# A change to a kernel

A Trainium2 kernel in raw Bass. Each change is traced through the code before it is run; then its result is given, and at the end why.

## The inputs

From the reference program:

~~~python
kernel_name = 'mk_gnn_ffn_d1_gnn_r32_b0f516'
~~~

The reference program's inputs, by name, type and shape:

~~~text
x: float32 [3125, 256]
src: int32 [53125]
dst: int32 [53125]
L0_gnn_Wq: float32 [256, 256]
L0_gnn_bq: float32 [256]
L0_gnn_Wk: float32 [256, 256]
L0_gnn_bk: float32 [256]
L0_gnn_Wv: float32 [256, 256]
L0_gnn_bv: float32 [256]
L0_gnn_Wskip: float32 [256, 256]
L0_gnn_bskip: float32 [256]
L0_gnn_ln1_g: float32 [256]
L0_gnn_ln1_b: float32 [256]
L0_gnn_W1: float32 [256, 1024]
L0_gnn_b1: float32 [1024]
L0_gnn_W2: float32 [1024, 256]
L0_gnn_b2: float32 [256]
L0_gnn_ln2_g: float32 [256]
L0_gnn_ln2_b: float32 [256]
L0_ffn_Wr: float32 [256, 8]
L0_ffn_br: float32 [8]
L0_ffn_W1: float32 [8, 256, 256]
L0_ffn_b1: float32 [8, 256]
L0_ffn_g1: float32 [8, 256]
L0_ffn_be1: float32 [8, 256]
L0_ffn_m1: float32 [8, 256]
L0_ffn_v1: float32 [8, 256]
L0_ffn_W2: float32 [8, 256, 256]
L0_ffn_b2: float32 [8, 256]
L0_ffn_g2: float32 [8, 256]
L0_ffn_be2: float32 [8, 256]
L0_ffn_m2: float32 [8, 256]
L0_ffn_v2: float32 [8, 256]
L0_ffn_Wo: float32 [8, 256, 256]
L0_ffn_bo: float32 [8, 256]
~~~

## The kernel

This version passes the check below. Parts that the changes do not touch are left out, as marked.

~~~python
from contextlib import ExitStack
import concourse.bass as bass
from concourse import mybir
F32 = mybir.dt.float32
BF16 = mybir.dt.bfloat16
I32 = mybir.dt.int32
ALU = mybir.AluOpType
ACT = mybir.ActivationFunctionType
AX = mybir.AxisListType
P = 128
N, HID, E = 3125, 256, 53125
H, D = 4, 64
# ... lines 13 to 34 stand in the diff
HALF = 313
HALVES = [(0, HALF), (HALF, GN)]
NE = 8
# ... lines 38 to 42 left out
def project(nc, ctx, io, keep):
    c = ExitStack()
    with c:
        def sb(name, shape, dt=F32):
            return c.enter_context(nc.sbuf_tensor(name, shape, dt))
        def pb(name, shape):
            return c.enter_context(nc.psum_tensor(name, shape, F32))
        def sem(name):
            return ctx.enter_context(nc.semaphore(name))
# ... lines 52 to 57 left out
        mv = sb("mv", [BP, NB, 2])
# ... lines 59 to 63 left out
        q32 = sb("q32", [BP, 2, HID])
        r32 = sb("r32", [BP, 2, HID])
# ... lines 66 to 96 stand in the diff
        psT = [pb(f"psT{b}", [P, 512]) for b in range(2)]
# ... lines 98 to 104 stand in the diff
        s_tab, s_tabpe = sem("s_tab"), sem("s_tabpe")
        s_st, s_mv, s_ve, s_rs = sem("s_st"), sem("s_mv"), sem("s_ve"), sem("s_rs")
# ... lines 107 to 109 left out
        ident, iotaF, iotaP, one = keep["ident"], keep["iotaF"], keep["iotaP"], keep["one"]
        ones = keep["ones"]
        q3 = keep["q3"]
        x_v = io["x"].rearrange("(t p) d -> p t d", p=BP)
        kv_v = io["kv"].rearrange("(t p) d -> p t d", p=BP)
        res_v = io["res"].rearrange("(t p) d -> p t d", p=BP)
# ... lines 116 to 132 stand in the diff
                    sp.dma_start(pint[0:TP, g, :], lasts[g * TP - 1:(g + 1) * TP - 1, :]).then_inc(s_ed, 16)
            sp.dma_start(xs[:, :, :], x_v).then_inc(s_x, 16)
# ... lines 135 to 141 left out
            sp.dma_start(rec_v, rec[:, :, :]).then_inc(s_rec, 16)
# ... lines 143 to 145 left out
                sp.dma_start(res_v[:, t, :], resst[:, b, :]).then_inc(s_reso[b], 16)
            with sp.Fori(0, NB - 1, 2) as t:
# ... lines 148 to 154 stand in the diff
                sp.wait_ge(s_kvo[b], 16 * ((NB + 1 - b) // 2))
                sp.wait_ge(s_reso[b], 16 * ((NB + 1 - b) // 2))
        @block.gpsimd
        def _(pool):
# ... lines 159 to 165 stand in the diff
            nc.gpsimd.iota(iof[:, :], pattern=[[1, P]], base=0, channel_multiplier=0).then_inc(s_iota, 1)
            nc.gpsimd.memset(mh[:, :], -0.5).then_inc(s_pad, 1)
            nc.gpsimd.memset(kvst[:, :, HID:VO], 0.0).then_inc(s_pad, 1)
            pool.wait_ge(s_pad, 1)
            pool.wait_ge(s_mv, NB)
            nc.gpsimd.tensor_scalar(ve[:, :], mv[:, :, 1], LN_EPS, None, ALU.add).then_inc(s_ve, 1)
# ... lines 172 to 192 left out
        def _(act):
            def part(t, b):
# ... lines 195 to 215 left out
        @block.tensor
        def _(pe):
# ... lines 218 to 229 stand in the diff
                for k in range(KC):
                    last = nc.tensor.transpose(psT[b][:, k * BP:(k + 1) * BP], xn[:, b, k * P:(k + 1) * P],
                                               ident[0:BP, 0:BP])
                last.then_inc(s_tr, 1)
            def products(t, b, fresh):
# ... lines 235 to 237 left out
                for w, ps in ((wqk, psW[b][0]), (wvs, psW[b][1])):
                    for k in range(KC):
                        last = nc.tensor.matmul(ps[0:BP, :], xnT[:, b, k, :], w[:, k, :], start=(k == 0), stop=(k == KC - 1))
# ... lines 241 to 246 left out
            with pe.Fori(2, NB - 1, 2) as t:
# ... lines 248 to 250 left out
                products(t + 1, 1, False)
            products(NB - 1, 0, False)
# ... lines 253 to 265 stand in the diff
            dve.wait_ge(s_iota, 5)
            nc.vector.tensor_copy(iotaP[:, :], iop[:, :]).then_inc(s_const, 1)
            nc.vector.tensor_copy(iotaF[:, :], iof[:, :]).then_inc(s_const, 1)
# ... lines 269 to 298 stand in the diff
            dve.wait_ge(s_x, 16)
            with dve.Fori(0, NB) as t:
                nc.vector.bn_stats(st[:, t, :], xs[:, t, :]).then_inc(s_st, 1)
            dve.wait_ge(s_st, NB)
            for t in range(NB):
                nc.vector.bn_aggr(mv[:, t, :], st[:, t, :]).then_inc(s_mv, 1)
# ... lines 305 to 336 left out
                norm(t + 3, 1)
            rows(NB - 3, 0, False)
# ... lines 339 to 371 stand in the diff
NV = 20
(T_IN, T_TAIL, T_CARRY, T_HEAD, T_IV, T_OUT, T_FAC) = range(1, 8)
NT = 7
def attend(nc, ctx, io, keep):
    c = ExitStack()
    with c:
        def sb(name, shape, dt=F32):
            return c.enter_context(nc.sbuf_tensor(name, shape, dt))
        def pb(name, shape):
            return c.enter_context(nc.psum_tensor(name, shape, F32))
        def sem(name):
            return ctx.enter_context(nc.semaphore(name))
# ... lines 384 to 397 stand in the diff
        nrow = sb("nrow", [R, P + 1])
        F1 = sb("F1", [R, P])
        F2 = sb("F2", [R, P])
        B1 = sb("B1", [R, P])
        Gm = sb("Gm", [R, P])
# ... lines 403 to 406 left out
        carry = sb("carry", [1, H, W + 1])
        back = sb("back", [1, H, W + 1])
        iv = sb("iv", [1, H, W])
        inh = sb("inh", [1, H, W])
        fd = sb("fd", [1, H])
# ... lines 412 to 425 stand in the diff
        s_mv, s_mp = sem("s_maxv"), sem("s_maxp")
        s_nrow, s_exp, s_fx = sem("s_nrow"), sem("s_exp"), sem("s_fx")
# ... lines 428 to 443 stand in the diff
                if not fresh:
                    sp.wait_ge(s_qe, CP * cc - CP)
                    held(sp, s_turn[0])
                    sp.wait_ge(s_noh, cc - 1)
# ... lines 448 to 455 left out
            sp.wait_ge(s_qe, CP * (C - 1))
            sp.wait_ge(s_noh, C - 1)
            sp.dma_start(ohT[0][:, :], drel_row[0:W * P].partition_broadcast(BP)).then_inc(s_bc[0], 16)
        @block.gpsimd
        def _(pool):
# ... lines 461 to 467 stand in the diff
                        pool.wait_ge(s_alpha, CP * cc - CP)
                        held(pool, s_turn[1])
                        pool.wait_ge(s_mp, NT * (cc - 2) + T_IN)
                        held(pool, s_turn[1])
                    nc.gpsimd.tensor_copy(idx[:, par, :], keep["srcI"][:, bass.ds(W * cc, W)]).then_inc(s_idx, 1)
                    nc.gpsimd.tensor_copy(stc[:, par, :, :], keep["startN"][:, bass.ds(W * cc, W)].unsqueeze(1)
                                          .broadcast_to([P, H, W])).then_inc(s_idx, 1)
# ... lines 475 to 484 stand in the diff
                    ).then_inc(s_kv[j], 16)
            walk(pool, at)
# ... lines 487 to 493 stand in the diff
                if not (fresh and j < CP):
                    if jj == 0 and not (isinstance(m, int) and m >= C):
                        act.wait_ge(s_mp, NT * m + T_IN)
                        nc.scalar.activation(nrow[:, 0:P], psM[0:R, P:2 * P], ACT.Copy).then_inc(s_nrow, 1)
                    if jj == 3 and not (isinstance(m, int) and m >= C):
                        act.wait_ge(s_mv, NV * m + V_DIFF)
# ... lines 500 to 513 stand in the diff
                last.then_inc(s_pv, 1)
            walk(act, at)
# ... lines 516 to 574 stand in the diff
            nc.vector.memset(acc[:, 12:NB, :], 0.0).then_inc(s_set, 1)
            nc.vector.memset(nrow[:, P:P + 1], 0.0).then_inc(s_set, 1)
            nc.vector.memset(tails[:, :, :], NEG).then_inc(s_set, 1)
            nc.vector.memset(heads[:, :, :], NEG).then_inc(s_set, 1)
            dve.wait_ge(s_set, 5)
            def build(half, cc, par):
                dve.wait_ge(s_bc[par], 16 * half + 16)
                nc.vector.tensor_scalar(ohT[par][:, :], ohT[par][:, :], iotaP[0:BP, 0:1], None, ALU.is_equal).then_inc(s_oht, 1)
                dve.wait_ge(s_oht, cc + 1)
# ... lines 584 to 601 stand in the diff
                if staged and jj == 1:
                    dve.wait_ge(s_mp, mp + T_TAIL)
                    nc.vector.tensor_copy(tails[:, :, 1:W + 1], psR[0:1, 0:R].rearrange("p (h w) -> p h w", h=H)).then_inc(s_mv, 1)
                    seen(V_TAIL)
# ... lines 606 to 611 left out
                if staged and jj == 2:
# ... lines 613 to 626 left out
                    nc.vector.tensor_scalar(oh0[:, :], iotaF[0:1, 0:BP], dstR[0:1, bass.ds(W * m, 1)], None,
                                            ALU.is_equal).then_inc(s_mv, 1)
                if staged and jj == 3:
                    dve.wait_ge(s_mp, mp + T_OUT)
                    nc.vector.tensor_tensor(dif[:, :, :], alm[:, :, :], psM[:, 256:256 + R].rearrange("p (h w) -> p h w", h=H),
# ... lines 632 to 643 stand in the diff
                    nc.vector.tensor_tensor_scan(out=F1[:, :], data0=nrow[:, 0:P], data1=psM[0:R, 0:P], initial=NEG,
                                                 op0=ALU.add, op1=ALU.max).then_inc(s_mv, 1)
                if staged and jj == 1:
                    dve.wait_ge(s_mp, mp + T_CARRY)
                    nc.vector.tensor_copy(cin[:, :], psR[0:R, 128:129]).then_inc(s_mv, 1)
# ... lines 649 to 654 left out
                if staged and jj == 2:
                    dve.wait_ge(s_mp, mp + T_IV)
                    nc.vector.tensor_copy(bin_[:, :], psR[0:R, 384:385]).then_inc(s_mv, 1)
                    seen(V_BIN)
                    nc.vector.tensor_tensor_scan(out=Gm[:, ::-1], data0=nrow[:, 1:P + 1][:, ::-1], data1=F2[:, ::-1],
# ... lines 660 to 700 stand in the diff
    c = ExitStack()
    with c:
        def sb(name, shape, dt=F32):
            return c.enter_context(nc.sbuf_tensor(name, shape, dt))
        def pb(name, shape):
            return c.enter_context(nc.psum_tensor(name, shape, F32))
        def sem(name):
            return ctx.enter_context(nc.semaphore(name))
        ident, acc, x1, mv3 = keep["ident"], keep["acc"], keep["x1"], keep["mv3"]
# ... lines 710 to 719 left out
        rec = sb("recden", [BP, NB, H])
# ... lines 721 to 729 left out
        mv = sb("mv1", [BP, GU, 2])
# ... lines 731 to 736 left out
        psT = [pb(f"psT2{b}", [P, 512]) for b in range(2)]
# ... lines 738 to 933 left out
def experts(nc, ctx, io, keep):
    c = ExitStack()
    with c:
        def sb(name, shape, dt=F32):
            return c.enter_context(nc.sbuf_tensor(name, shape, dt))
        def pb(name, shape):
            return c.enter_context(nc.psum_tensor(name, shape, F32))
        def sem(name):
            return ctx.enter_context(nc.semaphore(name))
        ident, x1, mv3 = keep["ident"], keep["x1"], keep["mv3"]
# ... lines 944 to 967 left out
        psT = [pb(f"psT3{b}", [P, 512]) for b in range(2)]
# ... lines 969 to 1035 left out
        def _(pe):
# ... lines 1037 to 1070 left out
            def third(g, e):
                q = jobs.index((2, e))
                pe.wait_ge(s_r, JF * NJ * g + JF * q + JF)
                for u in range(GU):
                    n = GU * (e + 1) + u
                    pe.wait_ge(s_cb, IT * g + n - 1)
                    for k in range(KC):
                        last = nc.tensor.matmul(psO[n % 2][0:BP, 0:HID], h2[:, e % 2, k, u * BP:(u + 1) * BP],
                                                we[2][:, e, k, :], start=(k == 0), stop=(k == KC - 1))
                    last.then_inc(s_l3, 1)
            def group(g, fresh, last_group):
                for q, (layer, e) in enumerate(jobs):
# ... lines 1083 to 1086 left out
                    for n, (m, a, b) in enumerate(parts):
                        if q or not fresh:
                            pe.wait_ge(s_r, JF * NJ * g + JF * (q - 1) + n + 1)
                        for k in range(KC):
                            x = xT[:, k, a:b] if layer == 1 else h1[:, e % 2, k, a:b]
                            last = nc.tensor.matmul(psF[n][:, 0:b - a], we[layer - 1][:, e, k, m * P:(m + 1) * P], x,
# ... lines 1093 to 1107 left out
            for k in range(4):
                last = nc.tensor.transpose(psO[0][:, k * NP:(k + 1) * NP], sc[:, k, :], ident[0:NP, 0:NP])
# ... lines 1110 to 1116 left out
        def _(dve):
            dve.wait_ge(s_rs, 1)
            def normal(g, fresh):
                if not fresh:
                    dve.wait_ge(s_tr, GU * g)
                for u in range(GU):
                    row = x1[:, bass.ds(GU * g + u, 1), :].rearrange("p t d -> p (t d)")
                    last = nc.vector.tensor_scalar(xg[:, u, :], row,
# ... lines 1125 to 1147 left out
            def sums(g, fresh):
                if not fresh:
                    dve.wait_ge(s_out, 16 * g)
                for n in range(IT):
                    u, e = n % GU, n // GU - 1
                    dve.wait_ge(s_l3, IT * g + n + 1)
                    ps = psO[n % 2][0:BP, 0:HID]
# ... lines 1155 to 1184 left out
            sums(G - 1, False)
def build(nc, io):
# ... lines 1187 to 1194 stand in the diff
            keep[name] = stack.enter_context(nc.sbuf_tensor("k_" + name, shape, dt))
        sb(ctx, "ident", [P, P])
        sb(ctx, "iotaF", [P, P])
        sb(ctx, "iotaP", [P, 1])
        sb(ctx, "one", [1, 1])
        sb(ctx, "ones", [P, 1])
        sb(ctx, "acc", [BP, NB, H * HW_])
# ... lines 1202 to 1210 stand in the diff
            project(nc, ctx, io, keep)
            attend(nc, ctx, io, keep)
        with ExitStack() as dense:
            sb(dense, "x1", [BP, NB, HID])
            sb(dense, "mv3", [BP, NB, 2])
            keep["we"] = [dense.enter_context(nc.sbuf_tensor(f"k_we{l}", [P, NE, KC, HID], F32)) for l in range(3)]
# ... lines 1217 to 1227 left out
    arrays, io = {}, {}
# ... lines 1229 to 1231 left out
        io[name] = nc.dram_tensor(f"in_{name}", a.shape, _mybir.dt.from_np(a.dtype), kind="ExternalInput").ap()
# ... lines 1233 to 1236 left out
~~~

## The check

Each version is built for the chip and then run in the instruction-level simulator with its race detector on. The run must end, and the outputs must be finite and agree with the reference within bounds. A version can fail by a data race, a semaphore race, a deadlock, NaN or inf, wrong values, a read of memory that it has not written, or a refusal by the build. The simulator fills memory that was never written with NaN and refuses most reads of bytes that still belong to an earlier tile. The race detector takes semaphore waits and drains, with what follows from them, as order. Queue order serves between TensorE's matmuls and transposes, except in the row-tile case below; on another engine it does not order a compute instruction's write after an earlier compute instruction's read, whatever the distance. It also counts as data races, when nothing orders them, two engines on one PSUM bank and 32-partition quadrant, reads included; two matmuls from different row tiles of one tiling mode into one bank and quadrant; and two Pool instructions in which different Q7 cores both read or both write the same 16 partitions, the cores being counted from each operand's start partition. A wait on an engine's compute instruction covers its earlier compute instructions. Most reads of SBUF or PSUM bytes last written under another tensor's name are refused, padding included.

## Change 1, to the kernel above

~~~diff
--- before.py
+++ after.py
@@ -13,22 +13,25 @@
 FF = 4 * HID
 NB, BP = 25, 125
 KC = HID // P
-TILES = (E + P - 1) // P
-TG, TP = 4, TILES // 4
-STEPS = TILES + NB - 1
-SG, SP_ = 4, STEPS // 4
-W = 20
-C = STEPS // W
-PAIRS = STEPS // 2
-CP = W // 2
-SLOT_PAIRS = 2 * CP
+LT = 2
+TL = LT * P
+TILES = (E + TL - 1) // TL
+TG, TP = 2, TILES // 2
+CP = 9
+C = 26
+STEPS = C * CP
+SG, SP_ = 2, STEPS // 2
+NBX = NB + 1
+W = LT * CP
+RING = 2 * CP
 R = H * W
 KVW = HID + H + HID
 VO = HID + H
 HW_ = D + 1
 NEG = -1.0e30
 FAR = 8192.0
-LAG = 15
+LAG = CP + 5
+NPS = 3
 GU = 5
 G = NB // GU
 GN = GU * BP
@@ -66,31 +69,33 @@
         kvst = sb("kvst", [BP, 2, KVW])
         resst = sb("resst", [BP, 2, HID])
         rest = sb("rest", [BP, 2, HID])
-        dint = sb("dint", [TP, TG, P], I32)
-        sint = sb("sint", [TP, TG, P], I32)
+        dint = sb("dint", [TP, TG, TL], I32)
+        sint = sb("sint", [TP, TG, TL], I32)
         pint = sb("pint", [TP, TG, 1], I32)
         pf = sb("pf", [TP, TG, 1])
-        ne = sb("ne", [TP, TG, P])
-        rec = sb("rec", [TP, TG, 3 * P])
-        io25 = sb("io25", [TP, NB], I32)
-        io25f = sb("io25f", [TP, NB])
-        before = sb("before", [TP, TG, NB])
-        ioS = sb("ioS", [NB, STEPS], I32)
-        ioSf = sb("ioSf", [NB, STEPS])
+        ne = sb("ne", [TP, TG, TL])
+        rec = sb("rec", [TP, TG, 3 * TL])
+        io25 = sb("io25", [TP, NBX], I32)
+        io25f = sb("io25f", [TP, NBX])
+        before = sb("before", [TP, TG, NBX])
+        ioS = sb("ioS", [NBX, STEPS], I32)
+        ioSf = sb("ioSf", [NBX, STEPS])
         ioG = sb("ioG", [SP_, SG], I32)
         ioGf = sb("ioGf", [SP_, SG])
-        first = sb("first", [NB, 1])
-        begun = sb("begun", [NB, STEPS])
+        first = sb("first", [NBX, 1])
+        begun = sb("begun", [NBX, STEPS])
+        tid = sb("tid", [SP_, SG])
         bs = sb("bs", [SP_, SG])
         bm = sb("bm", [SP_, SG])
         tidx = sb("tidx", [SP_, SG], I32)
-        grec = sb("grec", [SP_, SG, 3 * P])
-        drel = sb("drel", [SP_, SG, P])
-        drelb = sb("drelb", [SP_, SG, P], BF16)
-        mins = sb("mins", [SP_, 3, SG])
-        n0row = sb("n0row", [1, STEPS + 1])
-        v1 = sb("v1", [P, STEPS])
-        v2 = sb("v2", [P, STEPS])
+        grec = sb("grec", [SP_, SG, 3 * TL])
+        drel = sb("drel", [SP_, SG, TL])
+        drelb = sb("drelb", [SP_, SG, TL], BF16)
+        mins = sb("mins", [SP_, 3, LT, SG])
+        n0row = sb("n0row", [1, LT * STEPS + 1])
+        pbrow = sb("pbrow", [1, LT * STEPS])
+        v1 = sb("v1", [P, LT * STEPS])
+        v2 = sb("v2", [P, LT * STEPS])
         iop = sb("iop", [P, 1], I32)
         iof = sb("iof", [P, P], I32)
         psW = [[pb(f"psW{b}{k}", [P, 512]) for k in range(2)] for b in range(2)]
@@ -98,7 +103,7 @@
         psX = [pb(f"psX{b}", [P, 512]) for b in range(2)]
         s_x, s_w, s_b = sem("s_x"), sem("s_w"), sem("s_b")
         s_ed, s_rec, s_grec = sem("s_ed"), sem("s_rec"), sem("s_grec")
-        s_drel = sem("s_drel")
+        s_drel, s_tid = sem("s_drel"), sem("s_tid")
         s_kvo = [sem("s_kvo0"), sem("s_kvo1")]
         s_reso = [sem("s_reso0"), sem("s_reso1")]
         s_init, s_iota, s_const = sem("s_init"), sem("s_iota"), sem("s_const")
@@ -116,17 +121,17 @@
         rec_v = io["rec"].rearrange("(g p) d -> p g d", p=TP)
         drel_v = io["drel"].rearrange("(g p) d -> p g d", p=SP_)
         dst, src = io["dst"], io["src"]
-        FULL = 3 * TP * P
-        LAST = (TILES - 1) * P
+        FULL = TP * TL
+        LAST = (TILES - 1) * TL
         block = c.enter_context(nc.Block())
         @block.sync
         def _(sp):
             sp.wait_ge(s_init, 3)
             for t, a in ((dint, dst), (sint, src)):
-                sp.dma_start(t[:, 0:3, :], a[0:FULL].rearrange("(g p l) -> p g l", g=3, p=TP)).then_inc(s_ed, 16)
-                sp.dma_start(t[0:TP - 1, 3, :], a[FULL:LAST].rearrange("(p l) -> p l", l=P)).then_inc(s_ed, 16)
-                sp.dma_start(t[TP - 1:TP, 3, 0:E - LAST], a[LAST:E].rearrange("(p l) -> p l", p=1)).then_inc(s_ed, 16)
-            lasts = dst[0:LAST].rearrange("(t l) -> t l", l=P)[:, P - 1:P]
+                sp.dma_start(t[:, 0, :], a[0:FULL].rearrange("(p l) -> p l", l=TL)).then_inc(s_ed, 16)
+                sp.dma_start(t[0:TP - 1, 1, :], a[FULL:LAST].rearrange("(p l) -> p l", l=TL)).then_inc(s_ed, 16)
+                sp.dma_start(t[TP - 1:TP, 1, 0:E - LAST], a[LAST:E].rearrange("(p l) -> p l", p=1)).then_inc(s_ed, 16)
+            lasts = dst[0:LAST].rearrange("(t l) -> t l", l=TL)[:, TL - 1:TL]
             with nc.allow_non_contiguous_dma(reason="one word per edge tile"):
                 sp.dma_start(pint[1:TP, 0, :], lasts[0:TP - 1, :]).then_inc(s_ed, 16)
                 for g in range(1, TG):
@@ -148,7 +153,7 @@
                 store(t, 0)
                 store(t + 1, 1)
             store(NB - 1, 0)
-            sp.wait_ge(s_tab, 21)
+            sp.wait_ge(s_tab, 18)
             sp.dma_start(drel_v, drelb[:, :, :]).then_inc(s_drel, 16)
             sp.wait_ge(s_drel, 16)
             for b in range(2):
@@ -159,7 +164,7 @@
             nc.gpsimd.memset(dint[:, :, :], int(FAR)).then_inc(s_init, 1)
             nc.gpsimd.memset(sint[:, :, :], 0).then_inc(s_init, 1)
             nc.gpsimd.memset(pint[:, :, :], -1).then_inc(s_init, 1)
-            nc.gpsimd.iota(io25[:, :], pattern=[[BP, NB]], base=0, channel_multiplier=0).then_inc(s_iota, 1)
+            nc.gpsimd.iota(io25[:, :], pattern=[[BP, NBX]], base=0, channel_multiplier=0).then_inc(s_iota, 1)
             nc.gpsimd.iota(ioS[:, :], pattern=[[1, STEPS]], base=0, channel_multiplier=0).then_inc(s_iota, 1)
             nc.gpsimd.iota(ioG[:, :], pattern=[[SP_, SG]], base=0, channel_multiplier=1).then_inc(s_iota, 1)
             nc.gpsimd.iota(iop[:, :], pattern=[[0, 1]], base=0, channel_multiplier=1).then_inc(s_iota, 1)
@@ -218,12 +223,12 @@
             pe.wait_ge(s_const, 4)
             pe.wait_ge(s_tab, 7)
             for g in range(TG):
-                last = nc.tensor.matmul(psX[0][0:NB, 0:1], before[:, g, :], ones[0:TP, 0:1], start=(g == 0), stop=(g == TG - 1))
+                last = nc.tensor.matmul(psX[0][0:NBX, 0:1], before[:, g, :], ones[0:TP, 0:1], start=(g == 0), stop=(g == TG - 1))
             last.then_inc(s_tabpe, 1)
             pe.wait_ge(s_tab, 9)
             for g in range(SG):
-                nc.tensor.matmul(psX[1][0:SP_, g:g + 1], begun[:, g * SP_:(g + 1) * SP_], ones[0:NB, 0:1], start=True, stop=True)
-            nc.tensor.matmul(psX[0][0:1, 0:STEPS], ones[0:NB, 0:1], begun[:, :], start=True, stop=True).then_inc(s_tabpe, 1)
+                nc.tensor.matmul(psX[1][0:SP_, g:g + 1], begun[:, g * SP_:(g + 1) * SP_], ones[0:NBX, 0:1], start=True, stop=True)
+            nc.tensor.matmul(psX[0][0:1, 0:STEPS], ones[0:NBX, 0:1], begun[:, :], start=True, stop=True).then_inc(s_tabpe, 1)
             pe.wait_ge(s_w, 64)
             def rows(t, b):
                 pe.wait_ge(s_xn, t + 1)
@@ -253,13 +258,17 @@
             pe.wait_ge(s_tab, 24)
             pe.wait_ge(s_row, NB)
             for k, ps in ((0, psW[0][0]), (1, psW[0][1]), (2, psW[1][0])):
-                for g in range(SG):
-                    a = drel[:, g, :] if k == 1 else grec[:, g, k * P:(k + 1) * P]
-                    nc.tensor.transpose(ps[:, g * SP_:(g + 1) * SP_], a, ident[0:SP_, 0:SP_])
+                for l in range(LT):
+                    for g in range(SG):
+                        a = drel[:, g, l * P:(l + 1) * P] if k == 1 else grec[:, g, k * TL + l * P:k * TL + (l + 1) * P]
+                        at = l * STEPS + g * SP_
+                        nc.tensor.transpose(ps[:, at:at + SP_], a, ident[0:SP_, 0:SP_])
             for k, ps in ((0, psT[0]), (1, psT[1]), (2, psW[1][1])):
-                for g in range(SG):
-                    last = nc.tensor.matmul(ps[0:1, g * SP_:(g + 1) * SP_], mins[:, k, g:g + 1], ident[0:SP_, 0:SP_],
-                                            start=True, stop=True)
+                for l in range(LT):
+                    for g in range(SG):
+                        at = l * STEPS + g * SP_
+                        last = nc.tensor.matmul(ps[0:1, at:at + SP_], mins[:, k, l, g:g + 1], ident[0:SP_, 0:SP_],
+                                                start=True, stop=True)
             last.then_inc(s_tabpe, 1)
         @block.vector
         def _(dve):
@@ -269,30 +278,32 @@
             nc.vector.memset(ones[:, :], 1.0).then_inc(s_const, 1)
             dve.wait_ge(s_const, 3)
             nc.vector.tensor_scalar(ident[:, :], iotaF[:, :], iotaP[:, 0:1], None, ALU.is_equal).then_inc(s_const, 1)
-            dve.wait_ge(s_ed, 160)
-            nc.vector.tensor_copy(rec[:, :, 0:P], sint[:, :, :]).then_inc(s_tab, 1)
-            nc.vector.tensor_copy(rec[:, :, P:2 * P], dint[:, :, :]).then_inc(s_tab, 1)
+            dve.wait_ge(s_ed, 128)
+            nc.vector.tensor_copy(rec[:, :, 0:TL], sint[:, :, :]).then_inc(s_tab, 1)
+            nc.vector.tensor_copy(rec[:, :, TL:2 * TL], dint[:, :, :]).then_inc(s_tab, 1)
             nc.vector.tensor_copy(pf[:, :, :], pint[:, :, :]).then_inc(s_tab, 1)
             dve.wait_ge(s_tab, 3)
-            nc.vector.tensor_tensor(ne[:, :, 1:P], rec[:, :, P + 1:2 * P], rec[:, :, P:2 * P - 1], ALU.not_equal).then_inc(s_tab, 1)
-            nc.vector.tensor_tensor(ne[:, :, 0:1], rec[:, :, P:P + 1], pf[:, :, :], ALU.not_equal).then_inc(s_tab, 1)
+            nc.vector.tensor_tensor(ne[:, :, 1:TL], rec[:, :, TL + 1:2 * TL], rec[:, :, TL:2 * TL - 1], ALU.not_equal).then_inc(s_tab, 1)
+            nc.vector.tensor_tensor(ne[:, :, 0:1], rec[:, :, TL:TL + 1], pf[:, :, :], ALU.not_equal).then_inc(s_tab, 1)
             dve.wait_ge(s_tab, 5)
-            nc.vector.tensor_scalar(rec[:, :, 2 * P:3 * P], ne[:, :, :], NEG, None, ALU.mult).then_inc(s_tab, 1)
+            nc.vector.tensor_scalar(rec[:, :, 2 * TL:3 * TL], ne[:, :, :], NEG, None, ALU.mult).then_inc(s_tab, 1)
             nc.vector.tensor_copy(io25f[:, :], io25[:, :]).then_inc(s_const, 1)
             nc.vector.tensor_copy(ioSf[:, :], ioS[:, :]).then_inc(s_const, 1)
             nc.vector.tensor_copy(ioGf[:, :], ioG[:, :]).then_inc(s_const, 1)
             dve.wait_ge(s_const, 7)
-            nc.vector.tensor_tensor(before[:, :, :], io25f[:, :].unsqueeze(1).broadcast_to([TP, TG, NB]),
-                                    rec[:, :, 2 * P - 1:2 * P].broadcast_to([TP, TG, NB]), ALU.is_gt).then_inc(s_tab, 1)
+            nc.vector.tensor_tensor(before[:, :, :], io25f[:, :].unsqueeze(1).broadcast_to([TP, TG, NBX]),
+                                    rec[:, :, 2 * TL - 1:2 * TL].broadcast_to([TP, TG, NBX]), ALU.is_gt).then_inc(s_tab, 1)
             dve.wait_ge(s_tabpe, 1)
-            nc.vector.tensor_tensor(first[:, :], psX[0][0:NB, 0:1], iotaP[0:NB, :], ALU.add).then_inc(s_tab, 1)
+            nc.vector.tensor_tensor(first[:, :], psX[0][0:NBX, 0:1], iotaP[0:NBX, :], ALU.add).then_inc(s_tab, 1)
             dve.wait_ge(s_tab, 8)
             nc.vector.tensor_scalar(begun[:, :], ioSf[:, :], first[:, 0:1], None, ALU.is_ge).then_inc(s_tab, 1)
             dve.wait_ge(s_tabpe, 2)
             nc.vector.tensor_scalar(bs[:, :], psX[1][0:SP_, 0:SG], -1.0, None, ALU.add).then_inc(s_tab, 1)
-            nc.vector.tensor_scalar(keep["brow"][:, :], psX[0][0:1, 0:STEPS], -1.0, None, ALU.add).then_inc(s_tab, 1)
+            nc.vector.tensor_scalar(keep["brow"][:, :], psX[0][0:1, 0:STEPS], -1.0, NB - 1.0, ALU.add, ALU.min).then_inc(s_tab, 1)
             dve.wait_ge(s_tab, 11)
-            nc.vector.tensor_tensor(tidx[:, :], ioGf[:, :], bs[:, :], ALU.subtract).then_inc(s_tab, 1)
+            nc.vector.tensor_tensor(tid[:, :], ioGf[:, :], bs[:, :], ALU.subtract).then_inc(s_tid, 1)
+            dve.wait_ge(s_tid, 1)
+            nc.vector.tensor_scalar(tidx[:, :], tid[:, :], TILES - 1.0, None, ALU.min).then_inc(s_tab, 1)
             nc.vector.tensor_scalar(bm[:, :], bs[:, :], -float(BP), None, ALU.mult).then_inc(s_tab, 1)
             nc.vector.memset(n0row[:, :], NEG).then_inc(s_tab, 1)
             nc.vector.memset(one[:, :], 1.0).then_inc(s_tab, 1)
@@ -339,33 +350,40 @@
             norm(NB - 1, 0)
             rows(NB - 2, 1, False)
             rows(NB - 1, 0, False)
-            dve.wait_ge(s_grec, 64)
+            dve.wait_ge(s_grec, 16 * SG)
             dve.wait_ge(s_tab, 15)
             for g in range(SG):
-                nc.vector.tensor_scalar(drel[:, g, :], grec[:, g, P:2 * P], bm[:, g:g + 1], None, ALU.add).then_inc(s_tab, 1)
-            dve.wait_ge(s_tab, 19)
-            nc.vector.tensor_copy(drelb[:, 0:2, :], drel[:, 0:2, :]).then_inc(s_tab, 1)
-            nc.vector.tensor_copy(drelb[:, 2:4, :], drel[:, 2:4, :]).then_inc(s_tab, 1)
-            nc.vector.tensor_reduce(mins[:, 0, :], grec[:, :, 2 * P:3 * P], AX.X, ALU.min).then_inc(s_tab, 1)
-            nc.vector.tensor_reduce(mins[:, 1, :], grec[:, :, 2 * P + 1:3 * P], AX.X, ALU.min).then_inc(s_tab, 1)
-            nc.vector.tensor_copy(mins[:, 2, :], grec[:, :, 2 * P]).then_inc(s_tab, 1)
+                nc.vector.tensor_scalar(drel[:, g, :], grec[:, g, TL:2 * TL], bm[:, g:g + 1], None, ALU.add).then_inc(s_tab, 1)
+            dve.wait_ge(s_tab, 17)
+            nc.vector.tensor_copy(drelb[:, :, :], drel[:, :, :]).then_inc(s_tab, 1)
+            for l in range(LT):
+                at = 2 * TL + l * P
+                nc.vector.tensor_reduce(mins[:, 0, l, :], grec[:, :, at:at + P], AX.X, ALU.min).then_inc(s_tab, 1)
+                nc.vector.tensor_reduce(mins[:, 1, l, :], grec[:, :, at + 1:at + P], AX.X, ALU.min).then_inc(s_tab, 1)
+                nc.vector.tensor_copy(mins[:, 2, l, :], grec[:, :, at]).then_inc(s_tab, 1)
             nc.vector.memset(keep["fwd"][:, :, :, :], NEG).then_inc(s_tab, 1)
             nc.vector.memset(keep["bwd"][:, :, :, :], NEG).then_inc(s_tab, 1)
             dve.wait_ge(s_tabpe, 3)
-            nc.vector.tensor_copy(keep["srcI"][:, :], psW[0][0][:, 0:STEPS])
-            nc.vector.tensor_copy(keep["dstR"][:, :], psW[0][1][:, 0:STEPS])
-            nc.vector.tensor_copy(keep["startN"][:, :], psW[1][0][:, 0:STEPS])
-            nc.vector.tensor_scalar(v1[:, :], psW[0][1][:, 0:STEPS], 0.0, NEG, ALU.is_lt, ALU.mult).then_inc(s_tab, 1)
-            nc.vector.tensor_scalar(v2[:, :], psW[0][1][:, 0:STEPS], BP - 1.0, NEG, ALU.is_gt, ALU.mult).then_inc(s_tab, 1)
-            nc.vector.tensor_copy(n0row[:, 0:STEPS], psW[1][1][0:1, 0:STEPS]).then_inc(s_tab, 1)
-            dve.wait_ge(s_tab, 29)
+            def by_step(row):
+                return row.rearrange("p (s l) -> p l s", l=LT)
+            def as_made(ps, n):
+                return ps[0:n, 0:LT * STEPS].rearrange("p (l s) -> p l s", l=LT)
+            nc.vector.tensor_copy(by_step(keep["srcI"][:, :]), as_made(psW[0][0], P))
+            nc.vector.tensor_copy(by_step(keep["dstR"][:, :]), as_made(psW[0][1], P))
+            nc.vector.tensor_copy(by_step(keep["startN"][:, :]), as_made(psW[1][0], P))
+            nc.vector.tensor_scalar(by_step(v1[:, :]), as_made(psW[0][1], P), 0.0, NEG, ALU.is_lt, ALU.mult).then_inc(s_tab, 1)
+            nc.vector.tensor_scalar(by_step(v2[:, :]), as_made(psW[0][1], P), BP - 1.0, NEG, ALU.is_gt, ALU.mult).then_inc(s_tab, 1)
+            nc.vector.tensor_copy(by_step(n0row[:, 0:LT * STEPS]), as_made(psW[1][1], 1)).then_inc(s_tab, 1)
+            nc.vector.tensor_copy(by_step(pbrow[:, :]), as_made(psT[1], 1)).then_inc(s_tab, 1)
+            dve.wait_ge(s_tab, 30)
             nc.vector.tensor_tensor(keep["valN"][:, :], v1[:, :], v2[:, :], ALU.add)
-            nxt = n0row[:, 1:STEPS + 1].rearrange("p (c w) -> p c w", w=W)
+            nxt = n0row[:, 1:LT * STEPS + 1].rearrange("p (c w) -> p c w", w=W)
+            pasts = pbrow[:, :].rearrange("p (c w) -> p c w", w=W)
             for h in range(H):
-                nc.vector.tensor_copy(keep["fwd"][:, :, h, 1:W + 1], psT[0][0:1, 0:STEPS].rearrange("p (c w) -> p c w", w=W))
-                nc.vector.tensor_tensor(keep["bwd"][:, :, h, 1:W + 1],
-                                        psT[1][0:1, 0:STEPS].rearrange("p (c w) -> p c w", w=W)[:, :, ::-1],
-                                        nxt[:, :, ::-1], ALU.add)
+                for l in range(LT):
+                    nc.vector.tensor_copy(keep["fwd"][:, :, h, 1 + l:W + 1:LT],
+                                          psT[0][0:1, l * STEPS:(l + 1) * STEPS].rearrange("p (c j) -> p c j", c=C))
+                nc.vector.tensor_tensor(keep["bwd"][:, :, h, 1:W + 1], pasts[:, :, ::-1], nxt[:, :, ::-1], ALU.add)
                 nc.vector.tensor_copy(keep["nxt"][:, :, h, :], nxt)
 (V_ALPHA, V_F1, V_TAIL, V_CARRY, V_INH, V_CIN, V_F2, V_B1, V_HEAD, V_BACK, V_IV, V_FD, V_FMIN, V_NEXT, V_OH0, V_BIN, V_G,
  V_DIFF, V_FAC, V_RESC) = range(1, 21)
@@ -384,14 +402,14 @@
         ident, iotaF, iotaP, one = keep["ident"], keep["iotaF"], keep["iotaP"], keep["one"]
         q3, acc, brow = keep["q3"], keep["acc"], keep["brow"]
         dstR, valN = keep["dstR"], keep["valN"]
-        kv = sb("kvring", [P, 2 * SLOT_PAIRS, KVW])
+        kv = sb("kvring", [P, LT * RING, KVW])
         idx = sb("idx", [P, 2, W], I32)
         stc = sb("stc", [P, 2, H, W])
         ohT = [sb(f"ohT{b}", [BP, W * P], BF16) for b in range(2)]
         noh = sb("noh", [BP, 2])
-        oh = sb("oh", [P, 2, 2, BP])
+        oh = sb("oh", [P, NPS, LT, BP])
         oh0 = sb("oh0", [1, BP])
-        prod = sb("prod", [P, 2, 2 * HID])
+        prod = sb("prod", [P, 2, LT * HID])
         alpha = sb("alpha", [P, 2, H, W])
         alm = sb("alm", [P, H, W])
         dif = sb("dif", [P, H, W])
@@ -412,14 +430,14 @@
         fm = sb("fm", [1, H])
         fx = sb("fx", [1, H])
         fac = sb("fac", [BP, H])
-        psQ = [pb(f"psQ{b}", [P, 512]) for b in range(2)]
-        psA = [[pb(f"psA{b}{k}", [P, 512]) for k in range(2)] for b in range(2)]
+        psQ = [pb(f"psQ{b}", [P, 512]) for b in range(NPS)]
+        psA = [pb(f"psA{b}", [P, 512]) for b in range(NPS)]
         psM = pb("psM", [P, 512])
         psR = pb("psR", [P, 512])
         s_set = sem("s_set")
         s_turn = [sem("s_turn_sp"), sem("s_turn_pool")]
         s_idx = sem("s_idx")
-        s_kv = [sem(f"s_kv{k}") for k in range(SLOT_PAIRS)]
+        s_kv = [sem(f"s_kv{k}") for k in range(RING)]
         s_bc = [sem("s_bc0"), sem("s_bc1")]
         s_oht, s_noh = sem("s_oht"), sem("s_noh")
         s_qe, s_prod, s_alpha = sem("s_qe"), sem("s_prod"), sem("s_alpha")
@@ -428,16 +446,16 @@
         s_pv, s_oh, s_agg, s_acc = sem("s_pv"), sem("s_oh"), sem("s_agg"), sem("s_acc")
         drel_row = io["drel"].rearrange("s l -> (s l)")
         block = c.enter_context(nc.Block())
-        def walk(eng, at):
-            for j in range(SLOT_PAIRS):
+        def walk(eng, at, more=0):
+            for j in range(RING):
                 at(0, j, True)
-            with eng.Fori(1, PAIRS // SLOT_PAIRS) as i:
-                for j in range(SLOT_PAIRS):
+            with eng.Fori(1, STEPS // RING) as i:
+                for j in range(RING):
                     at(i, j, False)
-            for j in range(LAG + 1):
-                at(PAIRS // SLOT_PAIRS, j, False)
+            for j in range(LAG + 1 + more):
+                at(STEPS // RING, j, False)
         def scored(i):
-            return not (isinstance(i, int) and i >= PAIRS // SLOT_PAIRS)
+            return not (isinstance(i, int) and i >= STEPS // RING)
         @block.sync
         def _(sp):
             def fetch(cc, par, fresh):
@@ -461,7 +479,7 @@
             def at(i, j, fresh):
                 if not scored(i):
                     return
-                pair = SLOT_PAIRS * i + j
+                step = RING * i + j
                 cc, par = 2 * i + j // CP, j // CP
                 if j % CP == 0:
                     if not fresh:
@@ -475,10 +493,10 @@
                     pool.wait_ge(s_idx, 2 * cc + 2)
                     held(pool, s_turn[1])
                 if not fresh:
-                    pool.wait_ge(s_agg, pair - SLOT_PAIRS + 1)
+                    pool.wait_ge(s_agg, step - RING + 1)
                     held(pool, s_turn[1])
-                for k in range(2):
-                    slot = 2 * j + k
+                for k in range(LT):
+                    slot = LT * j + k
                     nc.gpsimd.indirect_dma_start(
                         out=kv[:, slot, :], out_offset=None, in_=io["kv"],
                         in_offset=bass.IndirectOffsetOnAxis(ap=idx[:, par, (slot % W):(slot % W) + 1], axis=0)
@@ -487,7 +505,6 @@
         @block.scalar
         def _(act):
             def at(i, j, fresh):
-                pair = SLOT_PAIRS * i + j
                 m = 2 * i + j // CP - 1
                 mpar = (j // CP + 1) % 2
                 jj = j % CP
@@ -500,14 +517,13 @@
                         out = kv[:, W * mpar:W * mpar + W, 0:H * HW_].rearrange("p w (h e) -> p h w e", h=H)[:, :, :, D]
                         nc.scalar.activation(out, dif[:, :, :], ACT.Exp, scale=SCALE).then_inc(s_exp, 1)
                         nc.scalar.activation(fx[:, :], fm[:, :], ACT.Exp, scale=SCALE).then_inc(s_fx, 1)
-                if fresh and j < LAG or not fresh and isinstance(i, int) and j >= LAG:
+                if fresh and j < LAG or not scored(i) and j >= LAG:
                     return
-                b = pair - LAG
-                sj = (j - LAG) % SLOT_PAIRS
+                sj = (j - LAG) % RING
                 bc = 2 * i + (j - LAG) // CP
                 act.wait_ge(s_exp, bc + 1)
-                for k in range(2):
-                    s = 2 * sj + k
+                for k in range(LT):
+                    s = LT * sj + k
                     for h in range(H):
                         last = nc.scalar.activation(kv[:, s, h * HW_:h * HW_ + D], kv[:, s, VO + h * D:VO + (h + 1) * D],
                                                     ACT.Copy, scale=kv[:, s, h * HW_ + D:(h + 1) * HW_])
@@ -516,59 +532,70 @@
         @block.tensor
         def _(pe):
             pe.wait_ge(s_set, 5)
-            def at(i, j, fresh):
-                pair = SLOT_PAIRS * i + j
-                cc, par, jj = 2 * i + j // CP, j // CP, j % CP
-                m = cc - 1
-                mpar = (par + 1) % 2
+            def expand(i, j, fresh):
+                step, cc, par, jj = RING * i + j, 2 * i + j // CP, j // CP, j % CP
+                if jj == 0:
+                    pe.wait_ge(s_oht, cc + 1)
+                if not (fresh and j < NPS):
+                    pe.wait_ge(s_prod, step - NPS + 1)
+                blk = nc.tensor.value_load(brow[0:1, bass.ds(step, 1)], min_val=0, max_val=NB - 1)
+                for k in range(LT):
+                    w = LT * jj + k
+                    for part in range(3):
+                        last = nc.tensor.matmul(psQ[j % NPS][:, k * HID:(k + 1) * HID], ohT[par][:, w * P:(w + 1) * P],
+                                                q3[:, part, bass.ds(blk, 1), :].rearrange("p a d -> p (a d)"),
+                                                start=(part == 0), stop=(part == 2))
+                last.then_inc(s_qe, 1)
+            def rest(i, j, fresh):
+                m = 2 * i + j // CP - 1
+                jj = j % CP
+                mpar = (j // CP + 1) % 2
                 staged = not (fresh and j < CP) and not (isinstance(m, int) and m >= C)
-                if scored(i):
-                    pe.wait_ge(s_oht, cc + 1)
-                    if not (fresh and j < 2):
-                        pe.wait_ge(s_prod, pair - 1)
-                    for k in range(2):
-                        blk = nc.tensor.value_load(brow[0:1, bass.ds(2 * pair + k, 1)], min_val=0, max_val=NB - 1)
-                        w = 2 * jj + k
-                        for part in range(3):
-                            last = nc.tensor.matmul(psQ[j % 2][:, k * HID:(k + 1) * HID], ohT[par][:, w * P:(w + 1) * P],
-                                                    q3[:, part, bass.ds(blk, 1), :].rearrange("p a d -> p (a d)"),
-                                                    start=(part == 0), stop=(part == 2))
-                    last.then_inc(s_qe, 1)
                 if staged and jj == 0:
                     pe.wait_ge(s_mv, NV * m + V_ALPHA)
                     pe.wait_ge(s_idx, 2 * m + 2)
                     nc.tensor.transpose(psM[0:R, 0:P], alm[:, :, :].rearrange("p h w -> p (h w)"), ident[:, :])
                     nc.tensor.transpose(psM[0:R, P:2 * P], stc[:, mpar, :, :].rearrange("p h w -> p (h w)"),
                                         ident[:, :]).then_inc(s_mp, 1)
-                    pe.wait_ge(s_mv, NV * m + V_F1)
-                    nc.tensor.matmul(psR[0:1, 0:R], F1[:, P - 1:P], ident[0:R, 0:R], start=True, stop=True).then_inc(s_mp, 1)
                 if staged and jj == 1:
                     pe.wait_ge(s_mv, NV * m + V_INH)
-                    nc.tensor.matmul(psR[0:R, 128:129], inh[:, :, :].rearrange("p h w -> p (h w)"), one[0:1, 0:1], start=True, stop=True).then_inc(s_mp, 1)
-                    pe.wait_ge(s_mv, NV * m + V_B1)
-                    nc.tensor.matmul(psR[0:1, 256:256 + R], B1[:, 0:1], ident[0:R, 0:R], start=True, stop=True).then_inc(s_mp, 1)
+                    nc.tensor.matmul(psR[0:R, 128:129], inh[:, :, :].rearrange("p h w -> p (h w)"), one[0:1, 0:1],
+                                     start=True, stop=True).then_inc(s_mp, 1)
                 if staged and jj == 2:
                     pe.wait_ge(s_mv, NV * m + V_IV)
                     nc.tensor.matmul(psR[0:R, 384:385], iv[:, :, :].rearrange("p h w -> p (h w)"), one[0:1, 0:1],
                                      start=True, stop=True).then_inc(s_mp, 1)
-                    pe.wait_ge(s_mv, NV * m + V_G)
-                    nc.tensor.transpose(psM[:, 256:256 + R], Gm[:, :], ident[0:R, 0:R]).then_inc(s_mp, 1)
                 if staged and jj == 4:
                     pe.wait_ge(s_fx, m + 1)
                     nc.tensor.matmul(psM[0:BP, 400:400 + H], oh0[:, :], fx[:, :], start=True, stop=True).then_inc(s_mp, 1)
-                if fresh and j < LAG or not fresh and isinstance(i, int) and j >= LAG:
-                    return
-                b = pair - LAG
-                sj = (j - LAG) % SLOT_PAIRS
-                pe.wait_ge(s_pv, b + 1)
-                pe.wait_ge(s_oh, b + 1)
-                if not (fresh and j < LAG + 2):
-                    pe.wait_ge(s_acc, 2 * b - 2)
-                for k in range(2):
-                    last = nc.tensor.matmul(psA[sj % 2][k][0:BP, 0:H * HW_], oh[:, sj % 2, k, :], kv[:, 2 * sj + k, 0:H * HW_],
-                                            start=True, stop=True)
-                last.then_inc(s_agg, 1)
-            walk(pe, at)
+                if not (fresh and j < LAG) and (scored(i) or j < LAG):
+                    b = RING * i + j - LAG
+                    sj = (j - LAG) % RING
+                    pe.wait_ge(s_pv, b + 1)
+                    pe.wait_ge(s_oh, b + 1)
+                    if not (fresh and j < LAG + NPS):
+                        pe.wait_ge(s_acc, b - NPS + 1)
+                    for k in range(LT):
+                        last = nc.tensor.matmul(psA[sj % NPS][0:BP, 0:H * HW_], oh[:, sj % NPS, k, :],
+                                                kv[:, LT * sj + k, 0:H * HW_], start=(k == 0), stop=(k == LT - 1))
+                    last.then_inc(s_agg, 1)
+                if staged and jj == 0:
+                    pe.wait_ge(s_mv, NV * m + V_F1)
+                    nc.tensor.matmul(psR[0:1, 0:R], F1[:, P - 1:P], ident[0:R, 0:R], start=True, stop=True).then_inc(s_mp, 1)
+                if staged and jj == 1:
+                    pe.wait_ge(s_mv, NV * m + V_B1)
+                    nc.tensor.matmul(psR[0:1, 256:256 + R], B1[:, 0:1], ident[0:R, 0:R], start=True, stop=True).then_inc(s_mp, 1)
+                if staged and jj == 2:
+                    pe.wait_ge(s_mv, NV * m + V_G)
+                    nc.tensor.transpose(psM[:, 256:256 + R], Gm[:, :], ident[0:R, 0:R]).then_inc(s_mp, 1)
+            def at(i, j, fresh):
+                if scored(i):
+                    expand(i, j, fresh)
+                if j > 0:
+                    rest(i, j - 1, fresh)
+                elif not fresh:
+                    rest(i - 1, RING - 1, False)
+            walk(pe, at, more=1)
         @block.vector
         def _(dve):
             nc.vector.memset(acc[:, 0:12, :], 0.0).then_inc(s_set, 1)
@@ -584,18 +611,18 @@
                 nc.vector.tensor_scalar(noh[:, par:par + 1], ohT[par][:, 0:1], -1.0, 1.0, ALU.mult, ALU.add).then_inc(s_noh, 1)
             build(0, 0, 0)
             def at(i, j, fresh):
-                pair = SLOT_PAIRS * i + j
+                step = RING * i + j
                 cc, par, jj = 2 * i + j // CP, j // CP, j % CP
                 m = cc - 1
                 mpar = (par + 1) % 2
                 mv = NV * m
                 mp = NT * m
                 staged = not (fresh and j < CP) and not (isinstance(m, int) and m >= C)
-                def seen(step):
-                    dve.wait_ge(s_mv, mv + step)
+                def seen(n):
+                    dve.wait_ge(s_mv, mv + n)
                 if staged and jj == 0:
                     dve.wait_ge(s_alpha, CP * m + CP)
-                    if not (fresh and j < 2 * CP):
+                    if not fresh:
                         seen(0)
                     nc.vector.tensor_tensor(alm[:, :, :], alpha[:, mpar, :, :],
                                             valN[:, bass.ds(W * m, W)].unsqueeze(1).broadcast_to([P, H, W]), ALU.add).then_inc(s_mv, 1)
@@ -632,12 +659,20 @@
                                             ALU.subtract).then_inc(s_mv, 1)
                 if scored(i):
                     dve.wait_ge(s_kv[j], 32 * i + 32)
-                    dve.wait_ge(s_qe, pair + 1)
+                    dve.wait_ge(s_qe, step + 1)
                     if not (fresh and j < 2):
-                        dve.wait_ge(s_alpha, pair - 1)
-                    nc.vector.tensor_tensor(prod[:, j % 2, :].rearrange("p (k d) -> p k d", k=2),
-                                            psQ[j % 2][:, :].rearrange("p (k d) -> p k d", k=2),
-                                            kv[:, 2 * j:2 * j + 2, 0:HID], ALU.mult).then_inc(s_prod, 1)
+                        dve.wait_ge(s_alpha, step - 1)
+                    nc.vector.tensor_tensor(prod[:, j % 2, :].rearrange("p (k d) -> p k d", k=LT),
+                                            psQ[j % NPS][:, :].rearrange("p (k d) -> p k d", k=LT),
+                                            kv[:, LT * j:LT * j + LT, 0:HID], ALU.mult).then_inc(s_prod, 1)
+                if not (fresh and j < LAG - 1) and (scored(i) or j < LAG - 1):
+                    b = step - LAG + 1
+                    sj = (j - LAG + 1) % RING
+                    if not (fresh and j < LAG - 1 + NPS):
+                        dve.wait_ge(s_agg, b - NPS + 1)
+                    nc.vector.tensor_tensor(oh[:, sj % NPS, :, :], iotaF[:, 0:BP].unsqueeze(1).broadcast_to([P, LT, BP]),
+                                            dstR[:, bass.ds(LT * b, LT)].unsqueeze(2).broadcast_to([P, LT, BP]),
+                                            ALU.is_equal).then_inc(s_oh, 1)
                 if staged and jj == 0:
                     dve.wait_ge(s_mp, mp + T_IN)
                     dve.wait_ge(s_nrow, m + 1)
@@ -660,41 +695,30 @@
                                                  initial=bin_[:, 0:1], op0=ALU.add, op1=ALU.max).then_inc(s_mv, 1)
                 if jj == CP - 2 and scored(i):
                     build(i + par, cc + 1, 1 - par)
-                if not (fresh and j < LAG) and not (not fresh and isinstance(i, int) and j >= LAG):
-                    b = pair - LAG
-                    sj = (j - LAG) % SLOT_PAIRS
-                    if not (fresh and j < LAG + 2):
-                        dve.wait_ge(s_agg, b - 1)
-                    nc.vector.tensor_tensor(oh[:, sj % 2, :, :], iotaF[:, 0:BP].unsqueeze(1).broadcast_to([P, 2, BP]),
-                                            dstR[:, bass.ds(2 * b, 2)].unsqueeze(2).broadcast_to([P, 2, BP]),
-                                            ALU.is_equal).then_inc(s_oh, 1)
                 if staged and jj == 6:
                     seen(V_RESC)
                 if not (fresh and j < LAG + 1):
-                    b = pair - LAG - 1
-                    sj = (j - LAG - 1) % SLOT_PAIRS
+                    b = step - LAG - 1
+                    sj = (j - LAG - 1) % RING
                     dve.wait_ge(s_agg, b + 1)
+                    blk = nc.vector.value_load(brow[0:1, bass.ds(b, 1)], min_val=0, max_val=NB - 1)
                     if not (fresh and j < LAG + 2):
-                        dve.wait_ge(s_acc, 2 * b)
-                    for k in range(2):
-                        blk = nc.vector.value_load(brow[0:1, bass.ds(2 * b + k, 1)], min_val=0, max_val=NB - 1)
-                        if k == 1:
-                            dve.wait_ge(s_acc, 2 * b + 1)
-                        row = acc[:, bass.ds(blk, 1), :].rearrange("p a d -> p (a d)")
-                        nc.vector.tensor_tensor(row, row, psA[sj % 2][k][0:BP, 0:H * HW_], ALU.add).then_inc(s_acc, 1)
+                        dve.wait_ge(s_acc, b)
+                    row = acc[:, bass.ds(blk, 1), :].rearrange("p a d -> p (a d)")
+                    nc.vector.tensor_tensor(row, row, psA[sj % NPS][0:BP, 0:H * HW_], ALU.add).then_inc(s_acc, 1)
                 if staged and jj == 5:
                     dve.wait_ge(s_mp, mp + T_FAC)
                     nc.vector.tensor_scalar(fac[:, :], psM[0:BP, 400:400 + H], noh[:, mpar:mpar + 1], None, ALU.add).then_inc(s_mv, 1)
-                    blk = nc.vector.value_load(brow[0:1, bass.ds(W * m, 1)], min_val=0, max_val=NB - 1)
+                    blk = nc.vector.value_load(brow[0:1, bass.ds(CP * m, 1)], min_val=0, max_val=NB - 1)
                     seen(V_FAC)
                     if not (fresh and j < LAG + 1):
-                        dve.wait_ge(s_acc, 2 * (pair - LAG))
+                        dve.wait_ge(s_acc, step - LAG)
                     row = acc[:, bass.ds(blk, 1), :].rearrange("p a (h e) -> p (a h) e", h=H)
                     nc.vector.tensor_tensor(row, row, fac[:, :].unsqueeze(2).broadcast_to([BP, H, HW_]), ALU.mult).then_inc(s_mv, 1)
                 if scored(i):
-                    dve.wait_ge(s_prod, pair + 1)
-                    nc.vector.tensor_reduce(alpha[:, par, :, 2 * jj:2 * jj + 2].rearrange("p h w -> p w h"),
-                                            prod[:, j % 2, :].rearrange("p (k h d) -> p k h d", k=2, h=H), AX.X, ALU.add
+                    dve.wait_ge(s_prod, step + 1)
+                    nc.vector.tensor_reduce(alpha[:, par, :, LT * jj:LT * jj + LT].rearrange("p h w -> p w h"),
+                                            prod[:, j % 2, :].rearrange("p (k h d) -> p k h d", k=LT, h=H), AX.X, ALU.add
                                             ).then_inc(s_alpha, 1)
             walk(dve, at)
 def mlp(nc, ctx, io, keep):
@@ -1187,8 +1211,8 @@
     io = dict(io)
     io["kv"] = nc.dram_tensor("kv_rows", [N, KVW], F32, kind="Internal").ap()
     io["res"] = nc.dram_tensor("residual", [N, HID], F32, kind="Internal").ap()
-    io["rec"] = nc.dram_tensor("tile_records", [TILES, 3 * P], F32, kind="Internal").ap()
-    io["drel"] = nc.dram_tensor("step_destinations", [STEPS, P], BF16, kind="Internal").ap()
+    io["rec"] = nc.dram_tensor("tile_records", [TILES, 3 * TL], F32, kind="Internal").ap()
+    io["drel"] = nc.dram_tensor("step_destinations", [STEPS, TL], BF16, kind="Internal").ap()
     with ExitStack() as ctx:
         keep = {}
         def sb(stack, name, shape, dt=F32):
@@ -1202,9 +1226,9 @@
         with ExitStack() as graph:
             sb(graph, "q3", [BP, 3, NB, HID], BF16)
             sb(graph, "brow", [1, STEPS], I32)
-            sb(graph, "srcI", [P, STEPS], I32)
+            sb(graph, "srcI", [P, LT * STEPS], I32)
             for n in ("dstR", "startN", "valN"):
-                sb(graph, n, [P, STEPS])
+                sb(graph, n, [P, LT * STEPS])
             for n in ("fwd", "bwd"):
                 sb(graph, n, [1, C, H, W + 1], BF16)
             sb(graph, "nxt", [1, C, H, W], BF16)
~~~

### Trace

1. Hunks in order.
   - Constants: 256-edge tiles, `LT=2`, `CP=9`, `C=26`, `RING=18`, `LAG=14`, `NPS=3`, and `NBX=26`.
   - `project` tiles are resized; `tid`, `pbrow` and `s_tid` are new.
   - Edge loads, the `s_ed` total and the `s_tab` counts change.
   - `psW` and `psT` columns are regrouped by sub-tile.
   - `fwd`, `bwd` and `nxt` are put in step order.
   - `attend`: three `psQ` and three `psA` banks, one `psA` accumulation per step, `oh` three deep and built a step earlier. PE is split into `expand` and `rest`, with `rest` one step late. `s_acc` counts one per step.
   - `build`: DRAM and kept shapes.

2. Arithmetic. `TILES` = ceil(53125/256) = 208 and `TP`=104. `STEPS`=234, `SP_`=117, `W`=18, `R`=72. The need is 208+24 = 232 steps, so two are spare. Block 25 compares 3125 with last destinations: 207 tiles count (the padded one ends in `FAR`), so `first[25]`=232. At 232 and 233 `bs`=25, and `tid` is 207 and 208, capped at 207. `brow` is capped at 24. `drel` = dst−3125 is negative for real edges and 5067 for padding, so the spare steps match no one-hot row.

3. Edge loads. `FULL`=26624 and `LAST`=52992; the middle piece is 103 rows, the last 133 words. `lasts` has 207 rows: 103 go to group 0 and rows 103 to 206 to group 1. DMAs: 6+1+1 = 8, which is `dve.wait_ge(s_ed, 128)`.

4. `s_tab`. It reaches 11 after `bs` and `brow`, then `tidx` 12, `bm` 13, `n0row` 14, `one` 15, two `drel` 17, `drelb` 18, six `mins` 24, two memsets 26, `v1`, `v2` 28, `n0row` 29, `pbrow` 30. The waits 17, 18 (SP), 24 (PE) and 30 each name the last writer needed. `tid` has its own `dve.wait_ge(s_tid, 1)`. The gather lines are left out; `s_grec` at `16 * SG` fits one gather per group.

5. Project PSUM. The largest column is 234+117+117 = 468 of 512. `psW` (4), `psT` (2) and `psX` (2) make eight banks. DVE reads follow `s_tabpe` 3. Is the order right? `by_step` puts column `l*234+s` at `2s+l`; `fwd` takes positions 1,3,..,17 and 2,4,..,18, nine each. `pbrow` and `n0row` are written before the wait for 30 and read after it.

6. Does visiting a split tile twice break the segment carry, now that two sub-tiles repeat? Lanes outside the block get `NEG` through `valN`, so the other block's segment carries only about `NEG` between visits, and `oh` excludes those lanes. Start flags cover the sub-tile boundary, since `ne` is formed over all 256 lanes.

7. Space. `kvring` falls from 40 to 36 slots, saving 8256 bytes; `oh` grows by 1000. `pbrow` adds 1872, but `ioS`, `ioSf` and `begun` each lose 824. Attend PSUM: 3+3+2 = 8 banks.

8. Ring phases. 18 is divisible by 2 and 3, so `j % 2`, `j % NPS` and `sj % NPS` continue across trips. `Fori(1, 13)` covers steps 18 to 233. The tail has j 0 to 14, and 15 on PE. The last aggregate, b=233, is `rest(13, 13)`, called at tail j=14; `rest(13, 14)` has m=26 and j=14, so it does nothing.

9. Trip boundary on PE. At i=1, j=0, `rest(0, 17, False)` gives b=3 and waits `s_acc` ≥ 1. At the tail `rest(12, 17)` gives m=24 and still runs its aggregate, b=219, because `scored(12)` holds. None is skipped or repeated.

10. PSUM reuse. `expand(s)` waits `s_prod` ≥ s−2, so product s−3 has read that `psQ` bank. Aggregate b waits `s_acc` ≥ b−2, so the add of b−3 has read that `psA` bank. In `psA`, `start=(k == 0)` lets the second sub-tile accumulate, as the Trainium skill's account of the first matmul of an accumulation group requires. In `psQ` the k=0 group is complete before k=1 clears bits.

11. `oh` moved. At step s it writes b=s−13 after `s_agg` ≥ b−2, so aggregate b−3 has read the slot; the first three writes, j=13 to 15, use fresh slots. PE waits `s_oh` b+1. In the tail j stops at 12, which is b=233.

12. Does the late `rest` deadlock? At step 9 DVE writes V_ALPHA, does product 9, then waits T_IN. PE issues it in `at(10)` after `expand(10)`, which needs product 7 only. At step 10 DVE waits T_TAIL, which follows the aggregate in `rest(9)`; later that aggregate needs `oh` from an earlier step and scaling whose exponential belongs to an earlier chunk. T_CARRY at jj 1 comes in `at(s+1)` and needs product s−2. T_IV is alike. T_FAC at step 14 comes in `at(14)`, which needs product 11. The add at step s needs aggregate s−15, issued in `at(s)` after `expand(s)`. Every edge goes to earlier work.

13. `s_mp` order stays IN, TAIL, CARRY, HEAD, IV, OUT, FAC. PE's `psM` and `psR` writes still wait on V_INH, V_B1, V_IV, V_G and `s_fx`, each after the preceding reader. ACT reads `psM` for `nrow`, and DVE's F1 read waits `s_nrow`, so those two do not meet on the bank.

14. Rescale. At step 9cc+5 the adds have reached b = 9cc+5−15 = 9m−1, the last step of chunk m−1. `s_acc` ≥ step−14 closes it, and `seen(V_RESC)` precedes b=9m at jj 6. So the factor meets exactly the earlier chunks. The block index is `brow[CP * m]`.

15. Gathers. Step s overwrites its slots after aggregate s−18, issued in PE `at(s-3)`; that aggregate waited for scaling, which followed V_DIFF and so all the chunk's products. Step 18 waits aggregate 0, available at `at(15)`. In ACT, b=18i−14 gives chunk 2i−2 and b=18i−9 gives 2i−1, both right for `s_exp`.

16. `ohT`. `build` at jj 7 makes chunk cc+1. The fetch waits `s_qe` ≥ 9cc, so every reader of the older chunk is done. PE waits `s_oht` only at jj 0, which serves the rest of the chunk. Chunk 26 has even parity, matching the spare fetch into `ohT[0]`. The `noh` rewrite comes after V_FAC was seen at jj 5. Fetch loop lines are partly left out.

17. Weighing. No fault was found in the printed lines. The riskiest new access is the three-deep `oh` and `psA` rotation under the delayed `rest`; `dve.wait_ge(s_agg, b - NPS + 1)` and `pe.wait_ge(s_acc, b - NPS + 1)` close it. The remaining risk is in lines left out. The forecast is a pass.

Verdict before the run: it passes the check (chance of passing: 86 in 100).

### Result

The version passed the check.

## Why change 1 passed

A near version deadlocked:

~~~text
DeadlockException: Deadlock detected!
simulate(): machine quiescent with 5 timeline(s) still parked — deadlock:
  The program has branches, so an instruction said to be still to come may never run.
  Core 0: DVE is stuck at I-562 (EventSemaphore, just before kernel.py:356): s_grec (Sem105) is 32 and must be >= 64. Everything found on this core that adds to it has run; PL I-139 (DMACopy, kernel.py:182) is the last in program order.
[cut]
~~~

From that version to this one:

~~~diff
--- before.py
+++ after.py
@@ -351,5 +351,5 @@
             rows(NB - 2, 1, False)
             rows(NB - 1, 0, False)
-            dve.wait_ge(s_grec, 64)
+            dve.wait_ge(s_grec, 16 * SG)
             dve.wait_ge(s_tab, 15)
             for g in range(SG):
~~~

The change lowers `SG` from 4 to 2, since `STEPS` is now 26 × 9 = 234 and `SP_` is 117. `grec` then holds two groups. A wait written as a number for four groups would ask for increments that no longer exist; `dve.wait_ge(s_grec, 16 * SG)` asks for 32.

The near version differs only there, with `dve.wait_ge(s_grec, 64)`. Its message says DVE is stuck with `s_grec` at 32, needing at least 64, and that everything found that adds to it has run, PL I-139 being the last. That is two DMAs of 16 each. The code is consistent with this: the next loop, `for g in range(SG)`, reads the two groups of `grec`. With DVE parked, `s_tab` cannot pass 15. So `sp.wait_ge(s_tab, 18)` and PE's `pe.wait_ge(s_tab, 24)` could not be met either; the message as cut does not print those two.

The rule comes from the message and the code: a `wait_ge` above the sum of all increments never ends. The Trainium skill's DMA page adds that only the full 16 of a DMA shows its data landed, so 32 is also the lowest value that is safe for two gathers. In the kernel before the change, `SG` of 4 matched 64.

On a chip. No chip run of this version is shown, and a pass in the simulator leaves that open.

The trace in hindsight. The forecast was right. Step 4 decided it: the gather lines are left out, and it judged that `16 * SG` "fits one gather per group"; the message's 32 confirms two increments of 16. The recount agrees on 8 edge DMAs for 128, `s_tab` ending at 30, `first[25]` of 232, 468 PSUM columns and aggregate b=233 in `rest(13, 13)`. Steps 4 and 16 rested partly on left-out lines; the pass settles both for the simulator. Step 12's deadlock question is settled by the completed run as well. Step 4 could have said what a stale 64 would do to DVE, and through `s_tab` to SP and PE.

To carry over. When a change alters how many groups a loop of DMAs covers, recount each wait for all of them as 16 times the new number of DMAs, where each adds 16. A number left from the old group count waits for ever if it is too high.
